# A change to a kernel

A Trainium2 kernel in Tile for eight cores. Each change is traced through the code before it is run; then its result is given, and at the end why.

## The inputs

From the reference program:

~~~python
kernel_name = 'mk_xattn_ffn_d1_seqx_r2_340537'
~~~

The reference program's inputs, by name, type and shape, before any split over the cores:

~~~text
x: bfloat16 [8, 512, 2048]
ctx_4096: bfloat16 [8, 512, 2048]
L0_ffn_W: bfloat16 [2048, 2048]
L0_ffn_bias: bfloat16 [2048]
L0_ffn_A: bfloat16 [16, 16, 2048]
L0_ffn_Bf: bfloat16 [16, 2048, 16]
L0_ffn_coeffs: bfloat16 [16]
L0_ffn_scales: bfloat16 [16]
~~~

## The kernel

This version passes the check below.

~~~python
import numpy as np
import concourse.bass as bass
import concourse.tile as tile
from concourse import mybir
from concourse.libnrt import (
    PhysicalAddress,
    get_dma_mask_from_physical,
    logical_to_physical_core_id,
)
BF = mybir.dt.bfloat16
FH = mybir.dt.float16
F32 = mybir.dt.float32
OP = mybir.AluOpType
ACT = mybir.ActivationFunctionType
ENG = mybir.EngineType
GROUPS = [list(range(8))]
P = 128
CORES = ("core_a", "core_b", "hbm")
def input_shard_spec():
    return {
        "x": (CORES, None, None),
        "ctx_4096": (CORES, None, None),
        "L0_ffn_W": (CORES, None),
        "L0_ffn_Bf": (None, CORES, None),
    }
def _bases():
    s = 1 / np.sqrt(512.0)
    ph = np.arange(256)[:, None] - 255.5
    ks = np.concatenate([[256], np.arange(1, 256)])[None, :]
    kn = 2 * np.arange(256)[None, :] + 1
    FC = s * np.cos(2 * np.pi * ks * ph / 512)
    FC[:, 0] = 0
    FS = s * np.sin(2 * np.pi * ks * ph / 512)
    NC = s * np.cos(2 * np.pi * kn * ph / 1024)
    NS = s * np.sin(2 * np.pi * kn * ph / 1024)
    KC = FC.copy()
    KC[:, 0] = 1 / 1024.0
    KC[0, 0] += 0.25
    KCo = np.zeros((128, 128))
    KCo[0, 0] = -0.25
    Dk = 2 * NC.sum(0)
    KN = NC.copy()
    KN[0] -= Dk / 2
    KNo = np.zeros((128, 256))
    KNo[0] = Dk / 2
    tau = np.concatenate([np.arange(256), 511 - np.arange(256)])[None, :]
    wr = np.where(ks.T == 256, 1.0, 2.0)
    IC, IS = wr * np.cos(2 * np.pi * ks.T * tau / 512), -2 * np.sin(2 * np.pi * ks.T * tau / 512)
    l = np.arange(512)[None, :]
    GC, GS = 0.5 * wr * np.cos(2 * np.pi * ks.T * l / 512), -np.sin(2 * np.pi * ks.T * l / 512)
    GS[0] = 1.0
    HC = np.cos(2 * np.pi * kn.T * l / 1024)
    HS = -np.sin(2 * np.pi * kn.T * l / 1024)
    fold = lambda m: m.reshape(2, 128, -1).transpose(1, 0, 2).reshape(128, -1)
    fwd = np.concatenate([fold(m) for m in (FC, FS, KC)] + [KCo] + [fold(m) for m in (NS, KN, NC)] + [KNo], 1)
    inv = np.concatenate([fold(m) for m in (IC, IS, GC, GS, HC, HS)], 1)
    eye = np.eye(128)
    eyes = np.concatenate([eye, eye, eye, -eye, eye[::-1]], 1)
    return (a.astype(np.float16) for a in (fwd, inv, eyes))
def kernel(tc, ins, outs):
    nc = tc.nc
    x, ctx = ins["x"], ins["ctx_4096"]
    W, A, Bf = ins["L0_ffn_W"], ins["L0_ffn_A"], ins["L0_ffn_Bf"]
    out = outs[0]
    fwd_np, inv_np, eyes_np = _bases()
    fwd_d = nc.inline_tensor(fwd_np, name="fwd_basis")
    inv_d = nc.inline_tensor(inv_np, name="inv_basis")
    eyes_d = nc.inline_tensor(eyes_np, name="eyes")
    NFW = fwd_np.shape[1]
    land = nc.dram_tensor("land", [4, 2, 8, P, 1024], BF)
    from contextlib import ExitStack
    with ExitStack() as es:
        pool = lambda name, bufs=1, **k: es.enter_context(tc.sbuf_pool(name=name, bufs=bufs, **k))
        const = pool("const")
        keep = pool("keep")
        small = pool("small", 4)
        mid = pool("mid")
        dbl = pool("dbl", 2)
        tri = pool("tri", 3)
        ps = es.enter_context(tc.psum_pool(name="ps", bufs=2))
        xt = keep.tile([P, 4, 2048], BF, name="xt")
        x2 = xt[:].bitcast(FH)
        wall = keep.tile([P, 8, 16, 256], FH, name="wall")
        wmine = keep.tile([P, 16, 256], FH, name="wmine")
        bias = keep.tile([P, 2048], BF, name="bias")
        fwd = const.tile([P, NFW], FH, name="fwd")
        inv = const.tile([P, 6, 2, 512], FH, name="inv")
        eyes = const.tile([P, 640], FH, name="eyes")
        eyeb = const.tile([P, 2, P], BF, name="eyeb")
        bt = const.tile([P, 2, 256], FH, name="bt")
        eps = const.tile([P, 1], F32, name="eps")
        junk = const.tile([P, 1], F32, name="junk")
        avg = const.tile([P, P], FH, name="avg")
        mrow = const.tile([P, 256], FH, name="mrow")
        xi = const.tile([P, 2], mybir.dt.int32, name="xi")
        ki = const.tile([P, 2, 4], mybir.dt.int32, name="ki")
        s1 = const.tile([P, 4, 4], F32, name="s1")
        s2 = const.tile([P, 4, 4], F32, name="s2")
        mv1 = const.tile([P, 4, 2], F32, name="mv1")
        rs1 = const.tile([P, 4], F32, name="rs1")
        wa = wall[:, 0:2].rearrange("p a j o -> p (a j o)").bitcast(BF).rearrange("p (i d) -> p i d", i=4)
        jk = wall[:, 2, 0:8].rearrange("p j o -> p (j o)")
        tt, ts = nc.vector.tensor_tensor, nc.vector.tensor_scalar
        slot = lambda l: l if l < 2 else 5 - l
        at = bass.IndirectOffsetOnAxis
        nc.vector.memset(eps[:], 1e-5)
        nc.vector.memset(avg[:], -1 / 2048.0)
        nc.scalar.activation(junk[:], eps[:], ACT.Sqrt)
        nc.gpsimd.iota(xi[:], pattern=[[-P, 2]], base=511, channel_multiplier=-1)
        for j in range(2):
            nc.sync.dma_start(out=xt[:, j, :], in_=x[0, j * P : (j + 1) * P, :])
            nc.gpsimd.indirect_dma_start(out=xt[:, 2 + j, :], out_offset=None, in_=x[0], in_offset=at(ap=xi[:, j : j + 1], axis=0))
        nc.gpsimd.iota(ki[:], pattern=[[-P * 4, 2], [1, 4]], base=2044, channel_multiplier=-4)
        kts = []
        def load_ctx(c):
            kt = tri.tile([P, 4, 512], BF, name="kt")
            nc.sync.dma_start(out=kt[:, 0:2, :], in_=ctx[0, 0:256, c * 512 : (c + 1) * 512].rearrange("(j p) f -> p j f", p=P))
            for j in range(2):
                nc.gpsimd.indirect_dma_start(
                    out=kt[:, 2 + j, :],
                    out_offset=None,
                    in_=ctx[0].rearrange("r (c f) -> (r c) f", c=4),
                    in_offset=at(ap=ki[:, j, c : c + 1], axis=0),
                )
            kts.append(kt)
        load_ctx(0)
        nc.sync.dma_start(out=fwd[:, 0:1664], in_=fwd_d[:, 0:1664])
        nc.sync.dma_start(out=inv[:, 0:2], in_=inv_d[:, 0:2048].rearrange("p (m t f) -> p m t f", m=2, t=2))
        load_ctx(1)
        nc.sync.dma_start(out=fwd[:, 1664:NFW], in_=fwd_d[:, 1664:NFW])
        nc.sync.dma_start(out=eyes[:], in_=eyes_d[:, :])
        bfl = small.tile([P, 2, 256], BF, name="bfl", bufs=1)
        cw = small.tile([P, 2, 2], BF, name="cw", bufs=1)
        wv = small.tile([P, 2], F32, name="wv", bufs=1)
        nc.sync.dma_start(out=wa[:, 0:2, :], in_=W[:, :].rearrange("(h p) d -> p h d", p=P))
        for h in range(2):
            nc.sync.dma_start(
                out=bfl[:, h, :].rearrange("p (e r) -> p e r", e=16),
                in_=Bf[:, h * P : (h + 1) * P, :].rearrange("e o r -> o e r"),
            )
            for i, nm in enumerate(("L0_ffn_coeffs", "L0_ffn_scales")):
                src = ins[nm][h * 8 : (h + 1) * 8].unsqueeze(1).unsqueeze(2).to_broadcast([8, 16, 1])
                nc.sync.dma_start(out=cw[:, h, i : i + 1], in_=src)
        nc.sync.dma_start(out=wa[:, 2:4, :], in_=A[:, :, :].rearrange("e r d -> (e r) d").rearrange("(h p) d -> p h d", p=P))
        load_ctx(2)
        nc.sync.dma_start(out=inv[:, 2:6], in_=inv_d[:, 2048:6144].rearrange("p (m t f) -> p m t f", m=4, t=2))
        nc.sync.dma_start(out=bias[:], in_=ins["L0_ffn_bias"][:].partition_broadcast(P))
        FC, FS, KC, NS, KN, NCW = range(6)
        fb0 = lambda a: fwd[:, a : a + P]
        fb = lambda m, t, f: fb0(m * 512 + (m >= 3) * P + t * 256 + f * P)
        kco = fwd[:, 1536:1664]
        kno = lambda f: fwd[:, 3200 + f * P : 3200 + (f + 1) * P]
        IC, IS, GC, GS, HC, HS = range(6)
        def dft(dst, m, src, extra=None, extra_src=None):
            pt = ps.tile([P, 2, 512], F32, name="dftps", tag="a")
            for f in range(2):
                ex = extra(f) if extra else None
                for t in range(2):
                    nc.tensor.matmul(pt[:, f, :], lhsT=fb(m, t, f), rhs=src[:, t, :], start=(t == 0), stop=(t == 1 and ex is None))
                if ex is not None:
                    nc.tensor.matmul(pt[:, f, :], lhsT=ex, rhs=extra_src, start=False, stop=True)
            nc.scalar.copy(dst, pt[:])
        KF, K, QF, Q, S = ([None] * 4 for _ in range(5))
        def k_fold(c, eng):
            kt = kts[c]
            KF[c] = ke, ko = dbl.tile([P, 2, 512], FH, name="ke"), dbl.tile([P, 2, 512], FH, name="ko")
            eng.tensor_tensor(out=ke[:], in0=kt[:, 0:2, :], in1=kt[:, 2:4, :], op=OP.add)
            eng.tensor_tensor(out=ko[:], in0=kt[:, 0:2, :], in1=kt[:, 2:4, :], op=OP.subtract)
        def k_cyc(c):
            ke, ko = KF[c]
            K[c] = kc, ks = tri.tile([P, 4, 512], FH, name="kc"), tri.tile([P, 4, 512], FH, name="ks")
            dft(kc[:, 0:2], KC, ke, lambda f: kco if f == 0 else None, ko[:, 0, :])
            dft(ks[:, 0:2], FS, ko)
        def k_odd(c):
            (ke, ko), (kc, ks) = KF[c], K[c]
            dft(kc[:, 2:4], KN, ke, kno, ko[:, 0, :])
            dft(ks[:, 2:4], NS, ko)
        def q_fold(c, eng):
            cs = slice(c * 512, (c + 1) * 512)
            xn = mid.tile([P, 4, 512], FH, name="xn")
            QF[c] = qe, qo = mid.tile([P, 2, 512], FH, name="qe"), mid.tile([P, 2, 512], FH, name="qo")
            for j in range(4):
                ts(out=xn[:, j, :], in0=xt[:, j, cs], scalar1=mv1[:, j, 0:1], scalar2=rs1[:, j : j + 1], op0=OP.subtract, op1=OP.mult)
            eng.tensor_tensor(out=qe[:], in0=xn[:, 0:2, :], in1=xn[:, 2:4, :], op=OP.add)
            eng.tensor_tensor(out=qo[:], in0=xn[:, 0:2, :], in1=xn[:, 2:4, :], op=OP.subtract)
        def q_dft(c):
            qe, qo = QF[c]
            Q[c] = qc, qs = mid.tile([P, 2, 512], FH, name="qc"), mid.tile([P, 2, 512], FH, name="qs")
            dft(qc[:], FC, qe)
            dft(qs[:], FS, qo)
        def cross(c):
            (qc, qs), (kc, ks) = Q[c], K[c]
            S[c] = s = mid.tile([P, 2, 2, 512], FH, name="S")
            tt(out=s[:, 0], in0=qc[:], in1=kc[:, 0:2], op=OP.mult)
            tt(out=s[:, 1], in0=qc[:], in1=ks[:, 0:2], op=OP.mult)
            tt(out=qc[:], in0=qs[:], in1=ks[:, 0:2], op=OP.mult)
            tt(out=s[:, 0], in0=s[:, 0], in1=qc[:], op=OP.add)
            tt(out=qs[:], in0=qs[:], in1=kc[:, 0:2], op=OP.mult)
            tt(out=s[:, 1], in0=s[:, 1], in1=qs[:], op=OP.subtract)
        cps = {}
        def corr(c, ct):
            cp = cps[c, ct] = ps.tile([P, 512], F32, name="cp", tag="corr")
            for i in range(4):
                m, f = divmod(i, 2)
                nc.tensor.matmul(cp[:], lhsT=S[c][:, m, f, ct * P : (ct + 1) * P], rhs=inv[:, IC + m, f, :], start=(i == 0), stop=(i == 3))
        wns = {}
        def top(c, ct):
            cp = cps[c, ct]
            m8 = small.tile([P, 8], F32, name="m8")
            n8 = small.tile([P, 8], F32, name="n8")
            nm = small.tile([P, 2], F32, name="nm")
            rest = dbl.tile([P, 512], F32, name="rest")
            ex = tri.tile([P, 512], FH, name="ex")
            nc.vector.max(out=m8[:], in_=cp[:])
            ts(out=nm[:, 0:1], in0=m8[:, 0:1], scalar1=-1.0, scalar2=None, op0=OP.mult)
            nc.scalar.activation(ex[:], cp[:], ACT.Exp, bias=nm[:, 0:1], scale=1.0)
            nc.vector.match_replace(out=rest[:], in_to_replace=m8[:], in_values=cp[:], imm_value=-3.0e38)
            nc.vector.max(out=n8[:], in_=rest[:])
            nc.vector.scalar_tensor_tensor(out=ex[:], in0=cp[:], scalar=n8[:, 3:4], in1=ex[:], op0=OP.is_ge, op1=OP.mult, accum_out=nm[:, 1:2])
            nc.vector.reciprocal(nm[:, 1:2], nm[:, 1:2])
            wns[c, ct] = ex, nm
        def top_scale(c, ct):
            ex, nm = wns[c, ct]
            nc.scalar.mul(ex[:], ex[:], nm[:, 1:2])
        WF = [None] * 4
        def w_fold(c, ct):
            if ct == 0:
                WF[c] = mid.tile([P, 4, 512], FH, name="wf")
            wn = wns[c, ct][0]
            wp = ps.tile([P, 4, P], F32, name="wp", tag="conv")
            for t in range(2):
                o2 = wp[:, 2 * t : 2 * t + 2, :]
                nc.tensor.matmul(o2, lhsT=wn[:, t * P : (t + 1) * P], rhs=eyes[:, 0:256], start=True, stop=False)
                nc.tensor.matmul(o2, lhsT=wn[:, 256 + t * P : 256 + (t + 1) * P], rhs=eyes[:, 256:512], start=False, stop=True)
            nc.scalar.copy(WF[c][:, :, ct * P : (ct + 1) * P], wp[:])
        WS = [None] * 4
        def w_dft(c):
            wfr = WF[c][:].rearrange("p (t e) c -> p e t c", e=2)
            WS[c] = wc, ws = mid.tile([P, 4, 512], FH, name="wc"), mid.tile([P, 4, 512], FH, name="ws")
            dft(wc[:, 0:2], FC, wfr[:, 0])
            dft(ws[:, 0:2], FS, wfr[:, 1])
            dft(wc[:, 2:4], NCW, wfr[:, 0])
            dft(ws[:, 2:4], NS, wfr[:, 1])
        PR = [None] * 4
        def conv_mul(c):
            (kc, ks), (wc, ws) = K[c], WS[c]
            pr = mid.tile([P, 4, 512], FH, name="pr")
            PR[c] = pr, ws
            for h in (slice(0, 2), slice(2, 4)):
                tt(out=pr[:, h], in0=kc[:, h], in1=wc[:, h], op=OP.mult)
                tt(out=wc[:, h], in0=ks[:, h], in1=wc[:, h], op=OP.mult)
                tt(out=ks[:, h], in0=ks[:, h], in1=ws[:, h], op=OP.mult)
                tt(out=ws[:, h], in0=kc[:, h], in1=ws[:, h], op=OP.mult)
                tt(out=pr[:, h], in0=pr[:, h], in1=ks[:, h], op=OP.add)
                tt(out=ws[:, h], in0=ws[:, h], in1=wc[:, h], op=OP.subtract)
                if h.start == 0:
                    nc.gpsimd.tensor_copy(ws[0:1, 0, :], kc[0:1, 0, :])
        cvs = {}
        def conv(c, l):
            cs = slice(c * 512, (c + 1) * 512)
            cv = cvs[c, l] = ps.tile([P, 512], F32, name="cv", tag="conv")
            nc.tensor.matmul(cv[:], lhsT=eyeb[:, l // 2, :], rhs=xt[:, slot(l), cs], start=True, stop=False)
            for i, (q, m, f) in enumerate((q, m, f) for q in (0, 2) for m in range(2) for f in range(2)):
                nc.tensor.matmul(cv[:], lhsT=inv[:, GC + q + m, f, l * P : (l + 1) * P], rhs=PR[c][m][:, q + f, :], start=False, stop=(i == 7))
        def conv_out(c, l):
            cs = slice(c * 512, (c + 1) * 512)
            cv = cvs[c, l]
            sq = dbl.tile([P, 512], FH, name="sq")
            nc.scalar.activation(sq[:], cv[:], ACT.Square, accum_out=s2[:, l, c : c + 1])
            nc.scalar.activation(x2[:, slot(l), cs], cv[:], ACT.Identity, accum_out=s1[:, l, c : c + 1])
        def w_small():
            tt(out=wv[:], in0=cw[:, :, 0], in1=cw[:, :, 1], op=OP.mult)
            for g in range(2):
                pt = ps.tile([P, 2, P], BF, name="pt", tag="conv")
                for h in range(2):
                    nc.tensor.transpose(pt[:, h, :], bfl[:, h, g * P : (g + 1) * P], eyeb[:, 0, :])
                ts(out=bt[:, g, :].rearrange("p (h q) -> p h q", h=2), in0=pt[:], scalar1=wv[:, g : g + 1], scalar2=None, op0=OP.mult)
        def w_eff(j):
            pw = ps.tile([P, 2, 256], F32, name="pw", tag="conv")
            for k in range(2):
                ds = slice((j + k) * P, (j + k + 1) * P)
                for g in range(2):
                    nc.tensor.matmul(pw[:, k, :], lhsT=wa[:, 2 + g, ds], rhs=bt[:, g, :], start=(g == 0), stop=False)
                for h in range(2):
                    nc.tensor.matmul(pw[:, k, h * P : (h + 1) * P], lhsT=wa[:, h, ds], rhs=eyes[:, 0:P], start=False, stop=(h == 1))
            nc.scalar.copy(wmine[:, j : j + 2, :], pw[:])
        def w_centre():
            pm = ps.tile([P, 256], F32, name="pm", tag="conv")
            for j in range(16):
                nc.tensor.matmul(pm[:], lhsT=avg[:], rhs=wmine[:, j, :], start=(j == 0), stop=(j == 15))
            nc.scalar.copy(mrow[:], pm[:])
            for j in range(0, 16, 4):
                nc.gpsimd.tensor_tensor(out=wmine[:, j : j + 4, :], in0=wmine[:, j : j + 4, :], in1=mrow[:].unsqueeze(1).to_broadcast([P, 4, 256]), op=OP.add)
        def w_gather():
            with tc.collective(replica_groups=GROUPS, shared_outs=[wall[:]], sems=1) as cc:
                inc = cc.remote_dma_broadcast_einops(
                    wall[:].rearrange("p r j o -> p r (j o)"),
                    wmine[:].rearrange("p j o -> p (j o)"),
                    remote_sem=cc.sems[0],
                    repeat="R p f -> S p R f",
                )
                cc.wait_inc(cc.sems[0], inc, acquire=[wall[:]])
        order = ExitStack()
        order.enter_context(tc.manual_schedule(engines={ENG.PE, ENG.Activation, ENG.DVE}))
        sm = small.tile([P, 2], F32, name="sm")
        nc.scalar.activation(jk, xt[:, 2, :], ACT.Square, accum_out=sm[:, 1:2])
        nc.scalar.activation(jk, xt[:, 2, :], ACT.Identity, accum_out=sm[:, 0:1])
        for j in (0, 1, 3):
            st = small.tile([P, 4, 6], F32, name="st")
            for c in range(4):
                nc.vector.bn_stats(out=st[:, c, :], in_=xt[:, j, c * 512 : (c + 1) * 512])
            nc.vector.bn_aggr(out=mv1[:, j, :], in_=st[:])
        k_fold(0, nc.vector)
        ts(out=sm[:], in0=sm[:], scalar1=1 / 2048.0, scalar2=None, op0=OP.mult)
        nc.vector.tensor_copy(mv1[:, 2, 0:1], sm[:, 0:1])
        tt(out=mv1[:, 2, 1:2], in0=sm[:, 0:1], in1=sm[:, 0:1], op=OP.mult)
        tt(out=mv1[:, 2, 1:2], in0=sm[:, 1:2], in1=mv1[:, 2, 1:2], op=OP.subtract)
        nc.scalar.activation(rs1[:], mv1[:, :, 1], ACT.Sqrt, bias=eps[:], scale=1.0)
        nc.scalar.activation(junk[:], rs1[:, 0:1], ACT.Exp, scale=0.0)
        nc.vector.reciprocal(rs1[:], rs1[:])
        q_fold(0, nc.vector)
        k_cyc(0)
        q_dft(0)
        k_odd(0)
        q_fold(1, nc.vector)
        k_fold(1, nc.vector)
        cross(0)
        k_cyc(1)
        corr(0, 0)
        nc.vector.tensor_copy(eyeb[:, 0, :], eyes[:, 0:P])
        nc.vector.tensor_copy(eyeb[:, 1, :], eyes[:, 512:640])
        load_ctx(3)
        for c in range(4):
            for i in range(4):
                if i < 3:
                    corr(c, i + 1)
                if i == 1 and c < 2:
                    k_fold(c + 2, nc.gpsimd)
                    q_fold(c + 2, nc.gpsimd)
                if c > 0 and i > 0:
                    conv_out(c - 1, i - 1)
                top(c, i)
                if i > 0:
                    w_fold(c, i - 1)
                if c > 0:
                    conv(c - 1, i)
                elif i == 0:
                    k_odd(1)
                elif i == 1:
                    q_dft(1)
                    w_small()
                else:
                    for j in range(4):
                        w_eff(8 * i - 16 + 2 * j)
                top_scale(c, i)
            if c > 0:
                conv_out(c - 1, 3)
            w_fold(c, 3)
            if c == 3:
                nc.scalar.activation(junk[:], wns[3, 3][1][:, 1:2], ACT.Sqrt)
            w_dft(c)
            if c < 3:
                cross(c + 1)
            conv_mul(c)
            if c == 0:
                w_centre()
                w_gather()
            if c < 2:
                k_cyc(c + 2)
                k_odd(c + 2)
                q_dft(c + 2)
            if c < 3:
                corr(c + 1, 0)
        xT = lambda l: wmine[:, (l % 2) * 8 : (l % 2) * 8 + 8, :].rearrange("p a (b q) -> p (a b) q", b=2)
        def transp(l, j0, n):
            tp = ps.tile([P, n, P], FH, name="tp", tag="corr")
            for j in range(n):
                nc.tensor.transpose(tp[:, j, :], x2[:, slot(l), (j0 + j) * P : (j0 + j + 1) * P], eyes[:, 0:P])
            nc.scalar.copy(xT(l)[:, j0 : j0 + n, :], tp[:])
        def ffn(fp, l, o0, js):
            for o in range(0, fp.shape[1]):
                for j in js:
                    nc.tensor.matmul(
                        fp[:, o, :].rearrange("p (r o) -> p r o", o=256),
                        lhsT=xT(l)[:, j, :],
                        rhs=wall[:, (o0 + o * 512) // 256 : (o0 + o * 512) // 256 + 2, j, :],
                        start=(j == 0),
                        stop=(j == 15),
                    )
        def rstd2(l):
            mv = small.tile([P, 4], F32, name="mv2")
            nc.vector.reduce_sum(mv[:, 0:1], s1[:, l, :], axis=mybir.AxisListType.X)
            nc.vector.reduce_sum(mv[:, 1:2], s2[:, l, :], axis=mybir.AxisListType.X)
            ts(out=mv[:, 0:2], in0=mv[:, 0:2], scalar1=1 / 2048.0, scalar2=None, op0=OP.mult)
            tt(out=mv[:, 2:3], in0=mv[:, 0:1], in1=mv[:, 0:1], op=OP.mult)
            tt(out=mv[:, 2:3], in0=mv[:, 1:2], in1=mv[:, 2:3], op=OP.subtract)
            nc.scalar.activation(mv[:, 3:4], mv[:, 2:3], ACT.Sqrt, bias=eps[:], scale=1.0)
            nc.vector.reciprocal(mv[:, 3:4], mv[:, 3:4])
            return mv
        def add_bias(l):
            nc.gpsimd.tensor_tensor(out=x2[:, slot(l), :], in0=x2[:, slot(l), :], in1=bias[:], op=OP.add)
        def finish_cols(cc, fp, mv, l, o0, n, sem):
            ob = dbl.tile([P, 1024], BF, name="ob")
            os_ = slice(o0, o0 + n)
            nc.vector.scalar_tensor_tensor(out=ob[:, 0:n], in0=fp.rearrange("p a b -> p (a b)")[:, 0:n], scalar=mv[:, 3:4], in1=x2[:, slot(l), os_], op0=OP.mult, op1=OP.add)
            ls = slice(l * P, (l + 1) * P)
            ld = land[l, o0 // 1024]
            for arm in tc.SwitchCoreId([ENG.Pool, ENG.SP], n=128):
                r = arm.logical % 8
                base = arm.logical - r
                phys = lambda q: logical_to_physical_core_id(base + q, arm.node_id_4, trn_type="TRN2")
                if r == 0:
                    if l == 0 and o0 == 0:
                        cc.wait_entry_barrier(synchronizes=[land[:]])
                    tot = sum(bin(get_dma_mask_from_physical(phys(q), arm.pa.phys)).count("1") for q in range(1, 8))
                    nc.sync.dma_start(out=out[0, ls, os_], in_=ob[:, 0:n])
                    cc.wait_inc(sem, tot, acquire=[ld])
                    for q in range(1, 8):
                        nc.sync.dma_start(out=out[q, ls, os_], in_=ld[q])
                else:
                    dp = PhysicalAddress.from_phys(phys(0), node_id=arm.node_id_4)
                    cc.remote_dma(
                        ld[r],
                        ob[:, 0:n],
                        remote_sem=sem,
                        pid=dp.pnc,
                        routing_id=dp.rid,
                        dma_engine_mask=get_dma_mask_from_physical(arm.pa.phys, dp.phys),
                    )
        with tc.collective(replica_groups=GROUPS, shared_outs=[land[:]], sems=8) as cc:
            fps = [ps.tile([P, 2, 512], F32, name="fp", tag="a") for _ in range(2)]
            transp(0, 0, 8)
            transp(0, 8, 4)
            ffn(fps[0], 0, 0, range(12))
            transp(1, 0, 8)
            transp(1, 8, 4)
            ffn(fps[1], 0, 1024, range(12))
            conv(3, 0)
            conv_out(3, 0)
            conv(3, 1)
            transp(0, 12, 4)
            conv_out(3, 1)
            mv = rstd2(0)
            add_bias(0)
            conv(3, 2)
            conv_out(3, 2)
            transp(1, 12, 4)
            ffn(fps[0], 0, 0, range(12, 16))
            conv(3, 3)
            conv_out(3, 3)
            finish_cols(cc, fps[0][:], mv, 0, 0, 1024, cc.sems[0])
            ffn(fps[1], 0, 1024, range(12, 16))
            finish_cols(cc, fps[1][:], mv, 0, 1024, 1024, cc.sems[1])
            for l in range(1, 4):
                mv = rstd2(l)
                add_bias(l)
                for oh in range(2):
                    if oh == 1 and l < 3:
                        transp(l + 1, 0, 8)
                        transp(l + 1, 8, 8)
                    fp = ps.tile([P, 2, 512], F32, name="fp", tag="a")
                    ffn(fp, l, oh * 1024, range(16))
                    finish_cols(cc, fp[:], mv, l, oh * 1024, 1024, cc.sems[l * 2 + oh])
        order.close()
~~~

## The check

Each version is built for the chip and then run in the instruction-level simulator with its race detector on. The run must end, and the outputs must be finite and agree with the reference within bounds. A version can fail by a data race, a semaphore race, a deadlock, NaN or inf, wrong values, a read of memory that it has not written, or a refusal by the build. The simulator fills memory that was never written with NaN and refuses most reads of bytes that still belong to an earlier tile. Tile gives a tile its slot at its first write; tiles of one tag take their slots in the order in which the code first writes them, while other ready work may be reordered; a deadlock over slots is found when the kernel is built.

## Change 1, to the kernel above

~~~diff
--- before.py
+++ after.py
@@ -25,37 +25,28 @@
     }
 def _bases():
     s = 1 / np.sqrt(512.0)
-    ph = np.arange(256)[:, None] - 255.5
     ks = np.concatenate([[256], np.arange(1, 256)])[None, :]
-    kn = 2 * np.arange(256)[None, :] + 1
-    FC = s * np.cos(2 * np.pi * ks * ph / 512)
+    cyc, odd = 2 * np.pi * ks / 512, 2 * np.pi * (2 * np.arange(256)[None, :] + 1) / 1024
+    j = np.arange(256)[:, None]
+    h = np.where(j == 0, 0.5, 1.0)
+    FC, FS, NC, NS = (s * f(w * (j - 255.5)) for w in (cyc, odd) for f in (np.cos, np.sin))
+    KC, KS, KN, KM = (s * f(w * j) * h for w in (cyc, odd) for f in (np.cos, np.sin))
     FC[:, 0] = 0
-    FS = s * np.sin(2 * np.pi * ks * ph / 512)
-    NC = s * np.cos(2 * np.pi * kn * ph / 1024)
-    NS = s * np.sin(2 * np.pi * kn * ph / 1024)
-    KC = FC.copy()
-    KC[:, 0] = 1 / 1024.0
-    KC[0, 0] += 0.25
-    KCo = np.zeros((128, 128))
-    KCo[0, 0] = -0.25
-    Dk = 2 * NC.sum(0)
-    KN = NC.copy()
-    KN[0] -= Dk / 2
-    KNo = np.zeros((128, 256))
-    KNo[0] = Dk / 2
-    tau = np.concatenate([np.arange(256), 511 - np.arange(256)])[None, :]
+    KS[:, 0] = 0
+    dc = np.zeros((256, 128))
+    dc[:, 0] = h[:, 0] / 1024
+    last = np.zeros((128, 128))
+    last[0, 0] = 0.5
     wr = np.where(ks.T == 256, 1.0, 2.0)
-    IC, IS = wr * np.cos(2 * np.pi * ks.T * tau / 512), -2 * np.sin(2 * np.pi * ks.T * tau / 512)
-    l = np.arange(512)[None, :]
-    GC, GS = 0.5 * wr * np.cos(2 * np.pi * ks.T * l / 512), -np.sin(2 * np.pi * ks.T * l / 512)
-    GS[0] = 1.0
-    HC = np.cos(2 * np.pi * kn.T * l / 1024)
-    HS = -np.sin(2 * np.pi * kn.T * l / 1024)
+    t = np.arange(256)[None, :] + 0.5
+    IC, IS = wr * np.cos(cyc.T * t), -wr * np.sin(cyc.T * t)
+    IC[0] = 0
+    HC, HS = np.cos(odd.T * t), -np.sin(odd.T * t)
     fold = lambda m: m.reshape(2, 128, -1).transpose(1, 0, 2).reshape(128, -1)
-    fwd = np.concatenate([fold(m) for m in (FC, FS, KC)] + [KCo] + [fold(m) for m in (NS, KN, NC)] + [KNo], 1)
-    inv = np.concatenate([fold(m) for m in (IC, IS, GC, GS, HC, HS)], 1)
+    fwd = np.concatenate([fold(m) for m in (FC, FS, KC, KS, dc)] + [last] + [fold(m) for m in (KN, KM, NC, NS)], 1)
+    inv = np.concatenate([fold(m) for m in (IC, IS, IC / 2, IS / 2, HC, HS)], 1)
     eye = np.eye(128)
-    eyes = np.concatenate([eye, eye, eye, -eye, eye[::-1]], 1)
+    eyes = np.concatenate([eye, eye, eye, -eye], 1)
     return (a.astype(np.float16) for a in (fwd, inv, eyes))
 def kernel(tc, ins, outs):
     nc = tc.nc
@@ -67,6 +58,7 @@
     inv_d = nc.inline_tensor(inv_np, name="inv_basis")
     eyes_d = nc.inline_tensor(eyes_np, name="eyes")
     NFW = fwd_np.shape[1]
+    flip_d = nc.dram_tensor("flip", [256, 2048], FH)
     land = nc.dram_tensor("land", [4, 2, 8, P, 1024], BF)
     from contextlib import ExitStack
     with ExitStack() as es:
@@ -82,11 +74,11 @@
         x2 = xt[:].bitcast(FH)
         wall = keep.tile([P, 8, 16, 256], FH, name="wall")
         wmine = keep.tile([P, 16, 256], FH, name="wmine")
-        bias = keep.tile([P, 2048], BF, name="bias")
         fwd = const.tile([P, NFW], FH, name="fwd")
-        inv = const.tile([P, 6, 2, 512], FH, name="inv")
-        eyes = const.tile([P, 640], FH, name="eyes")
-        eyeb = const.tile([P, 2, P], BF, name="eyeb")
+        inv = const.tile([P, 6, 2, 256], FH, name="inv")
+        eyes = const.tile([P, 512], FH, name="eyes")
+        vl = const.tile([P, 2048], BF, name="vl")
+        eyeb = const.tile([P, P], BF, name="eyeb")
         bt = const.tile([P, 2, 256], FH, name="bt")
         eps = const.tile([P, 1], F32, name="eps")
         junk = const.tile([P, 1], F32, name="junk")
@@ -94,27 +86,29 @@
         mrow = const.tile([P, 256], FH, name="mrow")
         xi = const.tile([P, 2], mybir.dt.int32, name="xi")
         ki = const.tile([P, 2, 4], mybir.dt.int32, name="ki")
-        s1 = const.tile([P, 4, 4], F32, name="s1")
-        s2 = const.tile([P, 4, 4], F32, name="s2")
+        ones = const.tile([1, P], FH, name="ones")
+        yi = const.tile([P, 2], mybir.dt.int32, name="yi")
         mv1 = const.tile([P, 4, 2], F32, name="mv1")
         rs1 = const.tile([P, 4], F32, name="rs1")
+        mr1 = const.tile([P, 4], F32, name="mr1")
         wa = wall[:, 0:2].rearrange("p a j o -> p (a j o)").bitcast(BF).rearrange("p (i d) -> p i d", i=4)
         jk = wall[:, 2, 0:8].rearrange("p j o -> p (j o)")
         tt, ts = nc.vector.tensor_tensor, nc.vector.tensor_scalar
-        slot = lambda l: l if l < 2 else 5 - l
         at = bass.IndirectOffsetOnAxis
         nc.vector.memset(eps[:], 1e-5)
         nc.vector.memset(avg[:], -1 / 2048.0)
+        nc.vector.memset(ones[:], 1.0)
         nc.scalar.activation(junk[:], eps[:], ACT.Sqrt)
         nc.gpsimd.iota(xi[:], pattern=[[-P, 2]], base=511, channel_multiplier=-1)
         for j in range(2):
             nc.sync.dma_start(out=xt[:, j, :], in_=x[0, j * P : (j + 1) * P, :])
             nc.gpsimd.indirect_dma_start(out=xt[:, 2 + j, :], out_offset=None, in_=x[0], in_offset=at(ap=xi[:, j : j + 1], axis=0))
-        nc.gpsimd.iota(ki[:], pattern=[[-P * 4, 2], [1, 4]], base=2044, channel_multiplier=-4)
+        nc.gpsimd.iota(ki[:], pattern=[[-P * 4, 2], [1, 4]], base=1020, channel_multiplier=-4)
+        nc.gpsimd.iota(yi[:], pattern=[[-P, 2]], base=255, channel_multiplier=-1)
         kts = []
         def load_ctx(c):
-            kt = tri.tile([P, 4, 512], BF, name="kt")
-            nc.sync.dma_start(out=kt[:, 0:2, :], in_=ctx[0, 0:256, c * 512 : (c + 1) * 512].rearrange("(j p) f -> p j f", p=P))
+            kt = dbl.tile([P, 4, 512], BF, name="kt")
+            nc.sync.dma_start(out=kt[:, 0:2, :], in_=ctx[0, 255:511, c * 512 : (c + 1) * 512].rearrange("(j p) f -> p j f", p=P))
             for j in range(2):
                 nc.gpsimd.indirect_dma_start(
                     out=kt[:, 2 + j, :],
@@ -123,11 +117,12 @@
                     in_offset=at(ap=ki[:, j, c : c + 1], axis=0),
                 )
             kts.append(kt)
+        nc.sync.dma_start(out=vl[:], in_=ctx[0, 511, :].partition_broadcast(P))
         load_ctx(0)
-        nc.sync.dma_start(out=fwd[:, 0:1664], in_=fwd_d[:, 0:1664])
-        nc.sync.dma_start(out=inv[:, 0:2], in_=inv_d[:, 0:2048].rearrange("p (m t f) -> p m t f", m=2, t=2))
+        nc.sync.dma_start(out=fwd[:, 0:2432], in_=fwd_d[:, 0:2432])
+        nc.sync.dma_start(out=inv[:], in_=inv_d[:, :].rearrange("p (m t f) -> p m t f", m=6, t=2))
         load_ctx(1)
-        nc.sync.dma_start(out=fwd[:, 1664:NFW], in_=fwd_d[:, 1664:NFW])
+        nc.sync.dma_start(out=fwd[:, 2432:NFW], in_=fwd_d[:, 2432:NFW])
         nc.sync.dma_start(out=eyes[:], in_=eyes_d[:, :])
         bfl = small.tile([P, 2, 256], BF, name="bfl", bufs=1)
         cw = small.tile([P, 2, 2], BF, name="cw", bufs=1)
@@ -142,47 +137,50 @@
                 src = ins[nm][h * 8 : (h + 1) * 8].unsqueeze(1).unsqueeze(2).to_broadcast([8, 16, 1])
                 nc.sync.dma_start(out=cw[:, h, i : i + 1], in_=src)
         nc.sync.dma_start(out=wa[:, 2:4, :], in_=A[:, :, :].rearrange("e r d -> (e r) d").rearrange("(h p) d -> p h d", p=P))
-        load_ctx(2)
-        nc.sync.dma_start(out=inv[:, 2:6], in_=inv_d[:, 2048:6144].rearrange("p (m t f) -> p m t f", m=4, t=2))
-        nc.sync.dma_start(out=bias[:], in_=ins["L0_ffn_bias"][:].partition_broadcast(P))
-        FC, FS, KC, NS, KN, NCW = range(6)
-        fb0 = lambda a: fwd[:, a : a + P]
-        fb = lambda m, t, f: fb0(m * 512 + (m >= 3) * P + t * 256 + f * P)
-        kco = fwd[:, 1536:1664]
-        kno = lambda f: fwd[:, 3200 + f * P : 3200 + (f + 1) * P]
+        FC, FS, KC, KS, KN, KM, NC, NS = range(8)
+        fb = lambda m, t, f: fwd[:, m * 512 + (m >= 4) * 384 + t * 256 + f * P :][:, 0:P]
         IC, IS, GC, GS, HC, HS = range(6)
-        def dft(dst, m, src, extra=None, extra_src=None):
+        vl2 = vl[:].bitcast(FH)
+        def dft(dst, m, src, extra=()):
             pt = ps.tile([P, 2, 512], F32, name="dftps", tag="a")
             for f in range(2):
-                ex = extra(f) if extra else None
-                for t in range(2):
-                    nc.tensor.matmul(pt[:, f, :], lhsT=fb(m, t, f), rhs=src[:, t, :], start=(t == 0), stop=(t == 1 and ex is None))
-                if ex is not None:
-                    nc.tensor.matmul(pt[:, f, :], lhsT=ex, rhs=extra_src, start=False, stop=True)
+                mms = [(fb(m, t, f), src[:, t, :]) for t in range(2)] + (list(extra) if f == 0 else [])
+                for i, (a, b) in enumerate(mms):
+                    nc.tensor.matmul(pt[:, f, :], lhsT=a, rhs=b, start=(i == 0), stop=(i == len(mms) - 1))
             nc.scalar.copy(dst, pt[:])
         KF, K, QF, Q, S = ([None] * 4 for _ in range(5))
         def k_fold(c, eng):
+            cs = slice(c * 512, (c + 1) * 512)
             kt = kts[c]
-            KF[c] = ke, ko = dbl.tile([P, 2, 512], FH, name="ke"), dbl.tile([P, 2, 512], FH, name="ko")
+            nc.scalar.mul(vl2[:, cs], vl[:, cs], 2.0)
+            ke, ko = mid.tile([P, 2, 512], FH, name="ke"), kt[:, 0:2, :].bitcast(FH)
+            KF[c] = ke, ko
             eng.tensor_tensor(out=ke[:], in0=kt[:, 0:2, :], in1=kt[:, 2:4, :], op=OP.add)
-            eng.tensor_tensor(out=ko[:], in0=kt[:, 0:2, :], in1=kt[:, 2:4, :], op=OP.subtract)
+            eng.tensor_tensor(out=ke[:], in0=ke[:], in1=vl2[:, cs].unsqueeze(1).to_broadcast([P, 2, 512]), op=OP.subtract)
+            eng.tensor_tensor(out=ko, in0=kt[:, 0:2, :], in1=kt[:, 2:4, :], op=OP.subtract)
         def k_cyc(c):
             ke, ko = KF[c]
             K[c] = kc, ks = tri.tile([P, 4, 512], FH, name="kc"), tri.tile([P, 4, 512], FH, name="ks")
-            dft(kc[:, 0:2], KC, ke, lambda f: kco if f == 0 else None, ko[:, 0, :])
-            dft(ks[:, 0:2], FS, ko)
+            dft(kc[:, 0:2], KC, ke)
+            const_part = [(fwd[:, 2048 + t * P : 2176 + t * P], ke[:, t, :]) for t in range(2)]
+            const_part.append((fwd[0:1, 2304:2432], vl2[0:1, c * 512 : (c + 1) * 512]))
+            dft(ks[:, 0:2], KS, ko, const_part)
         def k_odd(c):
             (ke, ko), (kc, ks) = KF[c], K[c]
-            dft(kc[:, 2:4], KN, ke, kno, ko[:, 0, :])
-            dft(ks[:, 2:4], NS, ko)
-        def q_fold(c, eng):
+            dft(kc[:, 2:4], KN, ke)
+            dft(ks[:, 2:4], KM, ko)
+        def q_fold(c, eng, norm=None):
             cs = slice(c * 512, (c + 1) * 512)
             xn = mid.tile([P, 4, 512], FH, name="xn")
-            QF[c] = qe, qo = mid.tile([P, 2, 512], FH, name="qe"), mid.tile([P, 2, 512], FH, name="qo")
+            qe = mid.tile([P, 2, 512], FH, name="qe")
+            QF[c] = qe, xn[:, 0:2, :]
             for j in range(4):
-                ts(out=xn[:, j, :], in0=xt[:, j, cs], scalar1=mv1[:, j, 0:1], scalar2=rs1[:, j : j + 1], op0=OP.subtract, op1=OP.mult)
+                if norm is nc.scalar:
+                    nc.scalar.activation(xn[:, j, :], xt[:, j, cs], ACT.Identity, bias=mr1[:, j : j + 1], scale=rs1[:, j : j + 1])
+                else:
+                    ts(out=xn[:, j, :], in0=xt[:, j, cs], scalar1=mv1[:, j, 0:1], scalar2=rs1[:, j : j + 1], op0=OP.subtract, op1=OP.mult)
             eng.tensor_tensor(out=qe[:], in0=xn[:, 0:2, :], in1=xn[:, 2:4, :], op=OP.add)
-            eng.tensor_tensor(out=qo[:], in0=xn[:, 0:2, :], in1=xn[:, 2:4, :], op=OP.subtract)
+            eng.tensor_tensor(out=xn[:, 0:2, :], in0=xn[:, 0:2, :], in1=xn[:, 2:4, :], op=OP.subtract)
         def q_dft(c):
             qe, qo = QF[c]
             Q[c] = qc, qs = mid.tile([P, 2, 512], FH, name="qc"), mid.tile([P, 2, 512], FH, name="qs")
@@ -197,26 +195,37 @@
             tt(out=s[:, 0], in0=s[:, 0], in1=qc[:], op=OP.add)
             tt(out=qs[:], in0=qs[:], in1=kc[:, 0:2], op=OP.mult)
             tt(out=s[:, 1], in0=s[:, 1], in1=qs[:], op=OP.subtract)
-        cps = {}
+        scs = {}
         def corr(c, ct):
-            cp = cps[c, ct] = ps.tile([P, 512], F32, name="cp", tag="corr")
-            for i in range(4):
-                m, f = divmod(i, 2)
-                nc.tensor.matmul(cp[:], lhsT=S[c][:, m, f, ct * P : (ct + 1) * P], rhs=inv[:, IC + m, f, :], start=(i == 0), stop=(i == 3))
+            cp = ps.tile([P, 2, 256], F32, name="cp", tag="corr")
+            for m in range(2):
+                for f in range(2):
+                    nc.tensor.matmul(cp[:, m, :], lhsT=S[c][:, m, f, ct * P : (ct + 1) * P], rhs=inv[:, IC + m, f, :], start=(f == 0), stop=(f == 1))
+            eo = dbl.tile([P, 2, 256], F32, name="eo")
+            nc.scalar.copy(eo[:], cp[:])
+            sc = dbl.tile([P, 2, 257], F32, name="sc")
+            scs[c, ct] = sc
+            flat = sc[:].rearrange("p a b -> p (a b)")
+            pool_tt = nc.gpsimd.tensor_tensor
+            pool_tt(out=flat[:, 1:256], in0=eo[:, 0, 0:255], in1=eo[:, 1, 0:255], op=OP.add)
+            pool_tt(out=flat[:, 257:512], in0=eo[:, 0, 1:256], in1=eo[:, 1, 1:256], op=OP.subtract)
+            pool_tt(out=flat[:, 512:513], in0=eo[:, 0, 255:256], in1=eo[:, 1, 255:256], op=OP.add)
+            pool_tt(out=flat[:, 0:1], in0=eo[:, 0, 0:1], in1=eo[:, 1, 0:1], op=OP.subtract)
         wns = {}
         def top(c, ct):
-            cp = cps[c, ct]
+            sc = scs[c, ct]
+            rest = mid.tile([P, 2, 256], F32, name="rest")
+            cp = sc[:, :, 0:256]
             m8 = small.tile([P, 8], F32, name="m8")
             n8 = small.tile([P, 8], F32, name="n8")
             nm = small.tile([P, 2], F32, name="nm")
-            rest = dbl.tile([P, 512], F32, name="rest")
-            ex = tri.tile([P, 512], FH, name="ex")
-            nc.vector.max(out=m8[:], in_=cp[:])
+            ex = tri.tile([P, 2, 256], FH, name="ex")
+            nc.vector.max(out=m8[:], in_=cp)
             ts(out=nm[:, 0:1], in0=m8[:, 0:1], scalar1=-1.0, scalar2=None, op0=OP.mult)
-            nc.scalar.activation(ex[:], cp[:], ACT.Exp, bias=nm[:, 0:1], scale=1.0)
-            nc.vector.match_replace(out=rest[:], in_to_replace=m8[:], in_values=cp[:], imm_value=-3.0e38)
+            nc.scalar.activation(ex[:], cp, ACT.Exp, bias=nm[:, 0:1], scale=1.0)
+            nc.vector.match_replace(out=rest[:], in_to_replace=m8[:], in_values=cp, imm_value=-3.0e38)
             nc.vector.max(out=n8[:], in_=rest[:])
-            nc.vector.scalar_tensor_tensor(out=ex[:], in0=cp[:], scalar=n8[:, 3:4], in1=ex[:], op0=OP.is_ge, op1=OP.mult, accum_out=nm[:, 1:2])
+            nc.vector.scalar_tensor_tensor(out=ex[:], in0=cp, scalar=n8[:, 3:4], in1=ex[:], op0=OP.is_ge, op1=OP.mult, accum_out=nm[:, 1:2])
             nc.vector.reciprocal(nm[:, 1:2], nm[:, 1:2])
             wns[c, ct] = ex, nm
         def top_scale(c, ct):
@@ -227,11 +236,11 @@
             if ct == 0:
                 WF[c] = mid.tile([P, 4, 512], FH, name="wf")
             wn = wns[c, ct][0]
-            wp = ps.tile([P, 4, P], F32, name="wp", tag="conv")
+            wp = ps.tile([P, 4, P], F32, name="wp", tag="corr")
             for t in range(2):
                 o2 = wp[:, 2 * t : 2 * t + 2, :]
-                nc.tensor.matmul(o2, lhsT=wn[:, t * P : (t + 1) * P], rhs=eyes[:, 0:256], start=True, stop=False)
-                nc.tensor.matmul(o2, lhsT=wn[:, 256 + t * P : 256 + (t + 1) * P], rhs=eyes[:, 256:512], start=False, stop=True)
+                for h in range(2):
+                    nc.tensor.matmul(o2, lhsT=wn[:, h, t * P : (t + 1) * P], rhs=eyes[:, h * 256 : (h + 1) * 256], start=(h == 0), stop=(h == 1))
             nc.scalar.copy(WF[c][:, :, ct * P : (ct + 1) * P], wp[:])
         WS = [None] * 4
         def w_dft(c):
@@ -239,41 +248,52 @@
             WS[c] = wc, ws = mid.tile([P, 4, 512], FH, name="wc"), mid.tile([P, 4, 512], FH, name="ws")
             dft(wc[:, 0:2], FC, wfr[:, 0])
             dft(ws[:, 0:2], FS, wfr[:, 1])
-            dft(wc[:, 2:4], NCW, wfr[:, 0])
+            dft(wc[:, 2:4], NC, wfr[:, 0])
             dft(ws[:, 2:4], NS, wfr[:, 1])
         PR = [None] * 4
         def conv_mul(c):
             (kc, ks), (wc, ws) = K[c], WS[c]
             pr = mid.tile([P, 4, 512], FH, name="pr")
-            PR[c] = pr, ws
+            PR[c] = pr, kc
             for h in (slice(0, 2), slice(2, 4)):
                 tt(out=pr[:, h], in0=kc[:, h], in1=wc[:, h], op=OP.mult)
+                tt(out=kc[:, h], in0=kc[:, h], in1=ws[:, h], op=OP.mult)
                 tt(out=wc[:, h], in0=ks[:, h], in1=wc[:, h], op=OP.mult)
-                tt(out=ks[:, h], in0=ks[:, h], in1=ws[:, h], op=OP.mult)
-                tt(out=ws[:, h], in0=kc[:, h], in1=ws[:, h], op=OP.mult)
-                tt(out=pr[:, h], in0=pr[:, h], in1=ks[:, h], op=OP.add)
-                tt(out=ws[:, h], in0=ws[:, h], in1=wc[:, h], op=OP.subtract)
-                if h.start == 0:
-                    nc.gpsimd.tensor_copy(ws[0:1, 0, :], kc[0:1, 0, :])
-        cvs = {}
-        def conv(c, l):
+                tt(out=ws[:, h], in0=ks[:, h], in1=ws[:, h], op=OP.mult)
+                tt(out=kc[:, h], in0=kc[:, h], in1=wc[:, h], op=OP.subtract)
+                tt(out=pr[:, h], in0=pr[:, h], in1=ws[:, h], op=OP.add)
+        cvs, evs, uvs = {}, {}, {}
+        def conv(c, i):
+            t, o = divmod(i, 2)
+            re, im = PR[c]
+            cv = cvs[c, i] = ps.tile([P, 512], F32, name="cv", tag="conv")
+            g, h = ((GC, re), (HS, im)) if o == 0 else ((HC, re), (GS, im))
+            mms = [(inv[:, m, f, t * P : (t + 1) * P], src[:, f + (2 if m >= HC else 0), :]) for m, src in (g, h) for f in range(2)]
+            if o == 0:
+                mms.insert(0, (ones[:], K[c][1][0:1, 0, :]))
+            for k, (a, b) in enumerate(mms):
+                nc.tensor.matmul(cv[:], lhsT=a, rhs=b, start=(k == 0), stop=(k == len(mms) - 1))
+        def conv_out(c, i, eng=None):
+            t, o = divmod(i, 2)
+            if o == 0:
+                evs[c, t] = mid.tile([P, 2, 512], FH, name="ev")
+            ev = evs[c, t]
+            nc.scalar.copy(ev[:, o, :], cvs[c, i][:])
+            if o == 1:
+                eng = eng or nc.gpsimd
+                uv = uvs[c, t] = mid.tile([P, 2, 512], FH, name="uv")
+                eng.tensor_tensor(out=uv[:, 0, :], in0=ev[:, 0, :], in1=ev[:, 1, :], op=OP.add)
+                eng.tensor_tensor(out=uv[:, 1, :], in0=ev[:, 0, :], in1=ev[:, 1, :], op=OP.subtract)
+        def residual(c, t):
+            both = slice(t, t + 3, 2)
             cs = slice(c * 512, (c + 1) * 512)
-            cv = cvs[c, l] = ps.tile([P, 512], F32, name="cv", tag="conv")
-            nc.tensor.matmul(cv[:], lhsT=eyeb[:, l // 2, :], rhs=xt[:, slot(l), cs], start=True, stop=False)
-            for i, (q, m, f) in enumerate((q, m, f) for q in (0, 2) for m in range(2) for f in range(2)):
-                nc.tensor.matmul(cv[:], lhsT=inv[:, GC + q + m, f, l * P : (l + 1) * P], rhs=PR[c][m][:, q + f, :], start=False, stop=(i == 7))
-        def conv_out(c, l):
-            cs = slice(c * 512, (c + 1) * 512)
-            cv = cvs[c, l]
-            sq = dbl.tile([P, 512], FH, name="sq")
-            nc.scalar.activation(sq[:], cv[:], ACT.Square, accum_out=s2[:, l, c : c + 1])
-            nc.scalar.activation(x2[:, slot(l), cs], cv[:], ACT.Identity, accum_out=s1[:, l, c : c + 1])
+            tt(out=x2[:, both, cs], in0=uvs[c, t][:], in1=xt[:, both, cs], op=OP.add)
         def w_small():
             tt(out=wv[:], in0=cw[:, :, 0], in1=cw[:, :, 1], op=OP.mult)
             for g in range(2):
                 pt = ps.tile([P, 2, P], BF, name="pt", tag="conv")
                 for h in range(2):
-                    nc.tensor.transpose(pt[:, h, :], bfl[:, h, g * P : (g + 1) * P], eyeb[:, 0, :])
+                    nc.tensor.transpose(pt[:, h, :], bfl[:, h, g * P : (g + 1) * P], eyeb[:])
                 ts(out=bt[:, g, :].rearrange("p (h q) -> p h q", h=2), in0=pt[:], scalar1=wv[:, g : g + 1], scalar2=None, op0=OP.mult)
         def w_eff(j):
             pw = ps.tile([P, 2, 256], F32, name="pw", tag="conv")
@@ -318,6 +338,7 @@
         nc.scalar.activation(rs1[:], mv1[:, :, 1], ACT.Sqrt, bias=eps[:], scale=1.0)
         nc.scalar.activation(junk[:], rs1[:, 0:1], ACT.Exp, scale=0.0)
         nc.vector.reciprocal(rs1[:], rs1[:])
+        nc.vector.scalar_tensor_tensor(out=mr1[:], in0=mv1[:, :, 0], scalar=-1.0, in1=rs1[:], op0=OP.mult, op1=OP.mult)
         q_fold(0, nc.vector)
         k_cyc(0)
         q_dft(0)
@@ -326,19 +347,19 @@
         k_fold(1, nc.vector)
         cross(0)
         k_cyc(1)
+        nc.vector.tensor_copy(eyeb[:], eyes[:, 0:P])
         corr(0, 0)
-        nc.vector.tensor_copy(eyeb[:, 0, :], eyes[:, 0:P])
-        nc.vector.tensor_copy(eyeb[:, 1, :], eyes[:, 512:640])
-        load_ctx(3)
+        corr(0, 1)
+        load_ctx(2)
         for c in range(4):
             for i in range(4):
-                if i < 3:
-                    corr(c, i + 1)
+                if c > 0 and i > 0:
+                    conv_out(c - 1, i - 1)
+                if i < 2:
+                    corr(c, i + 2)
                 if i == 1 and c < 2:
                     k_fold(c + 2, nc.gpsimd)
-                    q_fold(c + 2, nc.gpsimd)
-                if c > 0 and i > 0:
-                    conv_out(c - 1, i - 1)
+                    q_fold(c + 2, nc.vector, nc.scalar)
                 top(c, i)
                 if i > 0:
                     w_fold(c, i - 1)
@@ -348,6 +369,7 @@
                     k_odd(1)
                 elif i == 1:
                     q_dft(1)
+                    load_ctx(3)
                     w_small()
                 else:
                     for j in range(4):
@@ -355,27 +377,36 @@
                 top_scale(c, i)
             if c > 0:
                 conv_out(c - 1, 3)
+                residual(c - 1, 0)
             w_fold(c, 3)
             if c == 3:
                 nc.scalar.activation(junk[:], wns[3, 3][1][:, 1:2], ACT.Sqrt)
             w_dft(c)
             if c < 3:
                 cross(c + 1)
+            if c > 0:
+                residual(c - 1, 1)
             conv_mul(c)
             if c == 0:
                 w_centre()
                 w_gather()
             if c < 2:
                 k_cyc(c + 2)
-                k_odd(c + 2)
-                q_dft(c + 2)
             if c < 3:
                 corr(c + 1, 0)
+            if c < 2:
+                k_odd(c + 2)
+            if c < 3:
+                corr(c + 1, 1)
+            if c < 2:
+                q_dft(c + 2)
+        bias = vl
+        nc.sync.dma_start(out=bias[:], in_=ins["L0_ffn_bias"][:].partition_broadcast(P))
         xT = lambda l: wmine[:, (l % 2) * 8 : (l % 2) * 8 + 8, :].rearrange("p a (b q) -> p (a b) q", b=2)
         def transp(l, j0, n):
             tp = ps.tile([P, n, P], FH, name="tp", tag="corr")
             for j in range(n):
-                nc.tensor.transpose(tp[:, j, :], x2[:, slot(l), (j0 + j) * P : (j0 + j + 1) * P], eyes[:, 0:P])
+                nc.tensor.transpose(tp[:, j, :], x2[:, l, (j0 + j) * P : (j0 + j + 1) * P], eyes[:, 0:P])
             nc.scalar.copy(xT(l)[:, j0 : j0 + n, :], tp[:])
         def ffn(fp, l, o0, js):
             for o in range(0, fp.shape[1]):
@@ -389,20 +420,19 @@
                     )
         def rstd2(l):
             mv = small.tile([P, 4], F32, name="mv2")
-            nc.vector.reduce_sum(mv[:, 0:1], s1[:, l, :], axis=mybir.AxisListType.X)
-            nc.vector.reduce_sum(mv[:, 1:2], s2[:, l, :], axis=mybir.AxisListType.X)
-            ts(out=mv[:, 0:2], in0=mv[:, 0:2], scalar1=1 / 2048.0, scalar2=None, op0=OP.mult)
-            tt(out=mv[:, 2:3], in0=mv[:, 0:1], in1=mv[:, 0:1], op=OP.mult)
-            tt(out=mv[:, 2:3], in0=mv[:, 1:2], in1=mv[:, 2:3], op=OP.subtract)
-            nc.scalar.activation(mv[:, 3:4], mv[:, 2:3], ACT.Sqrt, bias=eps[:], scale=1.0)
+            st = small.tile([P, 4, 6], F32, name="st")
+            for c in range(4):
+                nc.vector.bn_stats(out=st[:, c, :], in_=x2[:, l, c * 512 : (c + 1) * 512])
+            nc.vector.bn_aggr(out=mv[:, 0:2], in_=st[:])
+            nc.scalar.activation(mv[:, 3:4], mv[:, 1:2], ACT.Sqrt, bias=eps[:], scale=1.0)
             nc.vector.reciprocal(mv[:, 3:4], mv[:, 3:4])
             return mv
         def add_bias(l):
-            nc.gpsimd.tensor_tensor(out=x2[:, slot(l), :], in0=x2[:, slot(l), :], in1=bias[:], op=OP.add)
+            nc.gpsimd.tensor_tensor(out=x2[:, l, :], in0=x2[:, l, :], in1=bias[:], op=OP.add)
         def finish_cols(cc, fp, mv, l, o0, n, sem):
-            ob = dbl.tile([P, 1024], BF, name="ob")
+            ob = mid.tile([P, 2048], BF, name="ob", tag=("wc", "ws")[o0 // 1024])
             os_ = slice(o0, o0 + n)
-            nc.vector.scalar_tensor_tensor(out=ob[:, 0:n], in0=fp.rearrange("p a b -> p (a b)")[:, 0:n], scalar=mv[:, 3:4], in1=x2[:, slot(l), os_], op0=OP.mult, op1=OP.add)
+            nc.vector.scalar_tensor_tensor(out=ob[:, 0:n], in0=fp.rearrange("p a b -> p (a b)")[:, 0:n], scalar=mv[:, 3:4], in1=x2[:, l, os_], op0=OP.mult, op1=OP.add)
             ls = slice(l * P, (l + 1) * P)
             ld = land[l, o0 // 1024]
             for arm in tc.SwitchCoreId([ENG.Pool, ENG.SP], n=128):
@@ -438,16 +468,21 @@
             conv(3, 0)
             conv_out(3, 0)
             conv(3, 1)
+            conv_out(3, 1, nc.vector)
+            residual(3, 0)
+            conv(3, 2)
+            conv_out(3, 2)
             transp(0, 12, 4)
-            conv_out(3, 1)
+            conv(3, 3)
+            conv_out(3, 3, nc.vector)
+            residual(3, 1)
             mv = rstd2(0)
             add_bias(0)
-            conv(3, 2)
-            conv_out(3, 2)
+            nc.sync.dma_start(out=flip_d[:, :].rearrange("(t p) d -> p t d", p=P), in_=x2[:, 2:4, :])
+            for j in range(2):
+                nc.gpsimd.indirect_dma_start(out=x2[:, 2 + j, :], out_offset=None, in_=flip_d[:, :], in_offset=at(ap=yi[:, j : j + 1], axis=0))
+            ffn(fps[0], 0, 0, range(12, 16))
             transp(1, 12, 4)
-            ffn(fps[0], 0, 0, range(12, 16))
-            conv(3, 3)
-            conv_out(3, 3)
             finish_cols(cc, fps[0][:], mv, 0, 0, 1024, cc.sems[0])
             ffn(fps[1], 0, 1024, range(12, 16))
             finish_cols(cc, fps[1][:], mv, 0, 1024, 1024, cc.sems[1])
~~~

### Trace

1. Hunks in order.
 - `_bases`: the ctx transform is centred on row 255, q and weight transforms on 255.5; `dc`, `last` and half-integer inverse tables are new; `inv` halves, `eyes` loses its flip.
 - Tiles: `flip_d`, `vl`, `ones`, `yi`, `mr1`; `bias`, `s1`, `s2`, `slot` go.
 - `load_ctx`: `kt` moves from three slots to two, rows 255..510 and 255..0.
 - `dft`, `k_fold`, `k_cyc`, `k_odd`, `q_fold`: new extras; `ke` has one slot, `ko` lies in `kt`, `qo` in `xn`.
 - `corr`, `top`, `w_fold`: `cp` is copied to `eo`, Pool builds `sc`; `wp` joins tag corr.
 - `conv_mul`, `conv`, `conv_out`, `residual`: the imaginary part goes in `kc`; `ev` and `uv` have one slot each.
 - Schedule: moved `corr`, `load_ctx`, `residual`; `bias = vl`.
 - Tail: `bn_stats` in `rstd2`, `ob` on tags wc/ws, reversal through `flip_d`.

2. Basis columns. FC, FS, KC, KS fill 0:2048, `dc` 2048:2304, `last` 2304:2432, then KN onwards. `fb` adds 384 for m >= 4: m=4 gives 2048+384=2432, and NFW=4480. The two DMAs split at 2432. `inv` is 6*2*256=3072 columns, all loaded. Every column read has a writer.

3. Context fold. `base=1020` is row 255 times 4; j=1, p=127 gives row 0. So `ke[j]` = v[255+j]+v[255-j]-2·v[511], with `vl2` = 2·v[511] by `nc.scalar.mul(vl2[:, cs], vl[:, cs], 2.0)`. Row j=0 counts v[255] twice; `h` = 0.5 corrects it. Row 511 minus itself is zero, so its absence is right. The old KN/KNo pair also subtracted v[511].

4. DC row. KS column 0 is zeroed and receives sum(h·ke)/1024 + 0.5·vl2 = (Σv-512·v511)/1024 + v511 = Σv/1024 + v511/2. The old KC/KCo gave Σ/1024 + 0.25(v0+v511) - 0.25(v0-v511), the same. Could this constant in `ks[0]` leak into products? It meets `qs[0]` in s0 and `ws[0]` in `pr`, both multiplied by inverse row 0, which `IC[0] = 0` makes zero. Against `qc[0]` or `wc[0]` it meets the zero from `FC[:, 0] = 0`. No leak.

5. Correlation. Centres 255.5 and 255 give e^{ik(τ-0.5)}. With t=j+0.5, E+O is τ=j+1 and E-O is τ=-j. `flat[1:256]` holds τ=1..255, `flat[0]` τ=0, `flat[257:512]` τ=511..257, `flat[512]` τ=256. `cp = sc[:, :, 0:256]` reads flat 0..255 and 257..512; unwritten flat 256 is skipped. The second half is τ=511-p, as `w_fold` needs.

6. PSUM in `corr`: m=0 finishes before m=1 starts in the same bank. The Trainium skill on PSUM says first_mm clears bits, not data, over the bank; m=0 is complete, so its values survive. Tags: a takes 4 banks, corr 2, conv 2, total 8. Pool reads `eo`, `sc` and `ev`, all SBUF; PSUM is read by ScalarE and VectorE only.

7. Convolution. Centres 255 and 255.5 give e^{ik(l+0.5)}; l=j is +t and l=511-j is -t, with the odd bins negated. With g=GC·re, s=GS·im, a=HC·re, b=HS·im, the outputs are g+b+(s+a) and g+b-(s+a). `conv` groups (GC, re),(HS, im) and (HC, re),(GS, im); `f + (2 if m >= HC else 0)` picks the halves. The constant enters the even part through `ones` times `K[c][1][0:1, 0, :]`, and `conv_mul` writes kc, not ks. Residual slices are 0,2 and 1,3, matching the reversed rows in xt.

8. Single slot `xn`. At c=0, i=1, `q_fold(2)` on ScalarE comes before `q_dft(1)`, which still reads xn(1). Does ScalarE stall for ever? PE needs `corr(0,3)`, then `w_fold(0,0)`, then `q_dft(1)`. `corr(0,3)`'s copy precedes q_fold on ScalarE; `w_fold` needs `top_scale(0,0)`, from i=0; its `wp` takes the free cp(0,2) slot. `q_dft(1)` fills two a tiles, and the two from `k_odd(1)` were copied at i=0. So PE finishes both transforms without ScalarE, xn(1) frees, ScalarE proceeds. For `q_fold(3)`, `q_dft(2)` ended the previous c. No cycle.

9. `ke`/`kt`: `k_fold(1)` follows `k_odd(0)`, `k_fold(2)` at i=1 follows `k_odd(1)` at i=0, and `k_fold(3)` follows `k_odd(2)`. `load_ctx(2)` needs slot 0 after `k_odd(0)`, `load_ctx(3)` slot 1 after `k_odd(1)`; both are already issued.

10. `sc`: two slots; `corr(0,2)` precedes `top(0,0)`, so Pool waits for VectorE, whose `top(0,0)` needs only sc(0,0). `corr(0,3)` needs eo(0,1), already consumed. `uv`: `conv_out(c-1, 3)` writes t=1 on Pool before `residual(c-1, 0)` in code; that residual needs only t=0 and runs next on VectorE. `conv_out(c-1, 2)` waits for Pool's t=0 sums, whose uv slot was freed by the previous c's residual. In the tail VectorE makes the sums, with residual(3,0) first. K has three slots; `k_cyc(3)` follows `conv(0,3)`. No cycle.

11. `bias = vl`: its DMA is after all vl2 reads on the same tile, so dependency tracking orders it. `ob` [P,2048] BF is 4 KiB, like wc; wc and ws were last read in `conv_mul(3)`.

12. `flip_d`: is the store ordered before the gathers? The store reads `x2[:, 2:4, :]`, each gather overwrites `x2[:, 2 + j, :]`. That write-after-read waits for the store's completion, which the Trainium skill on DMA says means the data has landed, so the DRAM read is covered too. Index 255-128j-p of flip holds l=256+128j+p. `transp(2..3)` and the bias additions of slots 2 and 3 come later; slots 0 and 1 were never reversed.

13. Space falls: bias goes, inv halves, and kt loses one slot of 4 KiB, ke two slots to one; growth in mid is about 6 KiB. No total near the limit. `max` and `match_replace` now take a two-run pattern with equal shapes; no line printed refuses it.

14. No fault was found. The riskiest access is the ScalarE write of xn(2) before `q_dft(1)`; it closes because both `dft` calls fit the two free a slots. What remains is whether the builder takes the strided `max` input and the K=1 matmuls. The forecast is a pass.

Verdict before the run: it passes the check (chance of passing: 77 in 100).

### Result

The version passed the check.

## Why change 1 passed

A near version deadlocked:

~~~text
concourse.bass_interp.DeadlockException: Deadlock detected!
Tile ke_757 (needed by I-758, InstTensorTensor from kernel.py::158) is waiting for a slot of tag 'ke' (without tag= or offset=, a tile's tag is its name) of pool 'mid' (bufs=1); all of that tag's slots are held by ke_388.
Tile eo_380 (needed by I-381, InstTensorCopy from kernel.py::205) is waiting for a slot of tag 'eo' (without tag= or offset=, a tile's tag is its name) of pool 'dbl' (bufs=2); all of that tag's slots are held by eo_324, eo_344.
If the tiles on a line above must be live at the same time, raise bufs= for their tag or give some of them another tag.
[cut]
~~~

From that version to this one:

~~~diff
--- before.py
+++ after.py
@@ -205,5 +205,5 @@
             nc.scalar.copy(eo[:], cp[:])
             sc = dbl.tile([P, 2, 257], F32, name="sc")
-            scs[c, ct] = sc, eo
+            scs[c, ct] = sc
             flat = sc[:].rearrange("p a b -> p (a b)")
             pool_tt = nc.gpsimd.tensor_tensor
@@ -214,5 +214,6 @@
         wns = {}
         def top(c, ct):
-            sc, rest = scs[c, ct]
+            sc = scs[c, ct]
+            rest = mid.tile([P, 2, 256], F32, name="rest")
             cp = sc[:, :, 0:256]
             m8 = small.tile([P, 8], F32, name="m8")
~~~

The riskiest place is `eo` in `corr`, a tag with two slots. At c=0, i=1, ScalarE's `nc.scalar.copy(eo[:], cp[:])` of `corr(0,3)` reuses the slot of `corr(0,1)`. Here that tile's last readers are Pool's four operations into `sc` (two adds, two subtracts), which need no later VectorE work: `scs[c, ct] = sc` drops `eo`, and `rest` has its own tile.

In the near version `sc, rest = scs[c, ct]` made `eo` the output of `match_replace`, so the slot stayed held until `top(0,1)`'s second `max`. On VectorE that stands behind the add and the subtract of `q_fold(2)`, whose `xn` comes from ScalarE activations queued behind the blocked copy. The engines are under `manual_schedule`, so neither queue can step over: a cycle.

The message names `eo_380` waiting on `eo_324` and `eo_344`. By their order they are likely `corr(0,3)`, `corr(0,1)` and `corr(0,2)`; `ke_388` likely follows in `k_fold(2)`, and `ke_757` in `k_fold(3)` is then a consequence. The slot rule comes from the message, the order from the code.

No program was built from the near version.

On a chip. No chip run of this version is shown, and a pass in the simulator leaves that open.

The trace in hindsight. The forecast was right. Step 10 decided it with "`corr(0,3)` needs eo(0,1), already consumed", but did not say what frees that slot, namely Pool's operations into the `sc` of `corr(0,1)`; step 14 ranked the `xn` write higher.

Step 10, "needs only sc(0,0)", is false: `top(0,0)` also needs the Exp result from ScalarE, behind `corr(0,2)`'s copy. That copy needs only its own matmuls and the `eo` slot of `corr(0,0)`, which Pool's operations free, so no cycle arises.

Step 6 lists `sc` among Pool's reads, but Pool only writes it; its conclusion about PSUM stands.

Step 13's "No total near the limit" is false. By the printed shapes the SBUF tiles come to about 193 KiB per partition, and the Trainium skill on SBUF gives about 208 KiB usable. Its saving from `bias` is also cancelled by `vl`, which has the same size; the total still falls.

Step 14's doubts about the strided `max` input and the K=1 matmuls are settled for build and simulator by the pass.

To carry over. When a scratch tile in a small tag is reused for a later result, recheck its new last reader: under a fixed engine order, no work ahead of that reader may wait on work queued behind the write of the tile that takes its slot.
